# A change to a kernel

A Trainium2 kernel in raw Bass. Each change is traced through the code before it is run; then its result is given, and at the end why.

## The inputs

From the reference program:

~~~python
kernel_name = 'mk_gnn_preln_d2_gnn_r8_4a5d30'
~~~

The reference program's inputs, by name, type and shape:

~~~text
x: float32 [6250, 256]
src: int32 [106250]
dst: int32 [106250]
edge_attr_4: float32 [106250, 4]
edge_attr_8: float32 [106250, 8]
node_vec1: float32 [6250, 1]
L0_gnn_W_sc0: float32 [64, 64]
L0_gnn_W_sc1: float32 [64, 64]
L0_gnn_W_lin1_0: float32 [64, 64]
L0_gnn_W_lin1_1: float32 [64, 64]
L0_gnn_fc_w0: float32 [8, 64]
L0_gnn_fc_w1: float32 [64, 256]
L0_gnn_W_lin2_0: float32 [128, 64]
L0_gnn_W_lin2_1: float32 [128, 64]
L1_gnn_W0: float32 [256, 256]
L1_gnn_al0: float32 [4, 64]
L1_gnn_ar0: float32 [4, 64]
L1_gnn_b0: float32 [256]
L1_gnn_W1: float32 [256, 256]
L1_gnn_al1: float32 [4, 64]
L1_gnn_ar1: float32 [4, 64]
L1_gnn_b1: float32 [256]
~~~

## The kernel

This version passes the check below. Parts that the changes do not touch are left out, as marked.

~~~python
from contextlib import ExitStack
import concourse.bass as bass
from concourse import mybir
F32 = mybir.dt.float32
I32 = mybir.dt.int32
ACT = mybir.ActivationFunctionType
ALU = mybir.AluOpType
AX = mybir.AxisListType
P = 128
N = 6250
E = 106250
D = 256
MUL = 64
HEADS = 4
HF = D // HEADS
NBAS = 8
RN = 64
# ... lines 18 to 22 left out
NW = 128
# ... lines 24 to 50 left out
def allocate(nc, ctx, io):
# ... lines 52 to 54 left out
    def sb(name, shape, dt=F32):
        return ctx.enter_context(nc.sbuf_tensor(name, shape, dt))
# ... lines 57 to 67 left out
    m.nodes = sb("nodes", [P, 5 * NC])
# ... lines 69 to 112 left out
def setup_stage(nc, m):
    io = m.io
    with ExitStack() as ctx:
        def sb(name, shape, dt=F32):
            return ctx.enter_context(nc.sbuf_tensor(name, shape, dt))
        def sem(name):
            return m.sems.enter_context(nc.semaphore(name))
# ... lines 120 to 176 left out
        def _(sp):
# ... lines 178 to 190 left out
            for c in range(2):
                for half in range(2):
                    rows = slice(half * MUL, half * MUL + MUL)
                    at = half * MUL
                    scalar_part = c == 0 and half == 0
                    todo.append((m.lin1[rows, c, at:at + MUL], io["W_lin1_0" if scalar_part else "W_lin1_1"]))
                    todo.append((m.lin1[rows, c, 2 * MUL + at:2 * MUL + at + MUL],
# ... lines 198 to 267 left out
        def _(dve):
# ... lines 269 to 299 left out
            marks["rows"] = count[0]
# ... lines 301 to 336 left out
            marks["table"] = count[0]
# ... lines 338 to 352 left out
            assert (marks["first"], marks["rows"], marks["table"], marks["flags"]) == (
# ... lines 354 to 411 left out
def node_buffers(m):
# ... lines 413 to 423 left out
    b.rows = part(2 * ZW)
# ... lines 425 to 448 left out
def input_stage(nc, m):
    V = nc.vector
    with ExitStack() as ctx:
        def sem(name):
            return m.sems.enter_context(nc.semaphore("in_" + name))
        def ps(name, cols):
            return ctx.enter_context(nc.psum_tensor("in_" + name, [P, cols], F32))
# ... lines 456 to 459 left out
        s_go, s_bn, s_mv, s_sd, s_rs, s_nm, s_h, s_pT, s_hT, s_pO, s_rows, s_skip = [
            sem(n) for n in ("go", "bn", "mv", "sd", "rs", "nm", "h", "pT", "hT", "pO", "rows", "skip")]
# ... lines 462 to 466 left out
        def _(sp):
# ... lines 468 to 473 left out
            def store(n, r):
                u = r % 2
                sp.wait_ge(s_rows, n + 1)
                sp.dma_start(rows_of(m.h_rows, n), tile(b.rows[u])).then_inc(st_rows[u], 16)
# ... lines 478 to 512 left out
        def _(act):
# ... lines 514 to 526 left out
            def copy_hT(n, r):
                act.wait_ge(s_pT, n + 1)
                wait_slot(act, s_pO, n, 2)
                nc.scalar.copy(b.hT[r % 2], pT[r % 2][:]).then_inc(s_hT, 1)
            def rows(n, r):
                u = r % 2
                act.wait_ge(s_skip, n + 1)
                act.wait_ge(st_rows[u], slot_stored(n, u))
                for t in range(2):
                    zs = m.nvec[:, bass.ds(n * 2 + (NT + t), 1)]
                    ins = nc.scalar.activation(tile(b.rows[u])[:, t, :], pO[u][t][:, 0:D], ACT.Copy, scale=zs)
                ins.then_inc(s_rows, 1)
            in_order(act, (0, hidden), (-1, sd), (1, copy_hT), (2, rows))
        @block.tensor
        def _(pe):
# ... lines 542 to 550 left out
            def products(n, r):
                u = r % 2
                pe.wait_ge(s_hT, n + 1)
                wait_slot(pe, s_rows, n, 2)
                for t in range(2):
                    for c in range(2):
                        out = pO[u][t][:, :].rearrange("p (k f) -> p k f", k=2)[:, :, c * P:(c + 1) * P]
                        ins = nc.tensor.matmul(out, b.hT[u][:, c * PB + t * P:c * PB + (t + 1) * P],
                                               m.lin1[:, c, :], start=(c == 0), stop=True, skip_group_check=True)
                ins.then_inc(s_pO, 1)
            in_order(pe, (0, transposes), (1, products))
# ... lines 562 to 567 left out
STAGED = G + NB + 1
def stage_sources(nc, act, m, v, idx, idx_ready):
    g = load_group(act, m, v)
    nc.scalar.copy(idx, m.src[:, bass.ds(g * G, G)]).then_inc(idx_ready, 1)
    return g
def stage_places(nc, act, m, v, g, staged, columns, staged_ready):
    first = load_columns(act, m, v)
    minus_base = m.minus_base[:, bass.ds(v, 1)]
    nc.scalar.activation(staged[:, 0:G], m.dst[:, bass.ds(g * G, G)], ACT.Identity, bias=minus_base)
    nc.scalar.activation(staged[:, G:STAGED], m.first[:, bass.ds(g, 1), :].rearrange("p o k -> p (o k)"), ACT.Relu,
                         bias=minus_base)
    nc.scalar.copy(columns, m.pick_cols[:, bass.ds(first, NW)]).then_inc(staged_ready, 1)
def relative_places(V, rel, staged):
    places = staged[:, 0:G].rearrange("p (j t) -> p j t", j=NB)
    beyond = staged[:, G:G + NB].rearrange("p (j o) -> p j o", o=1).broadcast_to([P, NB, 2])
# ... lines 583 to 587 left out
def picked_nodes(V, pick, columns, staged):
    return V.tensor_scalar(pick, columns, staged[:, G + NB:STAGED], None, ALU.is_equal)
def conv_stage(nc, m):
    V = nc.vector
    UNIT = 4
    BLOCKS = 8
    with ExitStack() as ctx:
        def sem(name):
            return m.sems.enter_context(nc.semaphore("ce_" + name))
        free, free_nodes = [0], [4 * NC]
        def part(width, parts=P, slots=2):
            a = [m.scratch[0:parts, free[0] + u * width:free[0] + (u + 1) * width] for u in range(slots)]
            free[0] += slots * width
            assert free[0] <= SCRATCH
            return a
        def nodes_part(width, slots):
            a = [m.nodes[:, free_nodes[0] + u * width:free_nodes[0] + (u + 1) * width] for u in range(slots)]
            free_nodes[0] += slots * width
            assert free_nodes[0] <= 5 * NC
            return a
        xg = part(UNIT * D, slots=4)
        hots = part(G * 4 * TW)
        hidT = part(GE // 2)
        ea8 = part(GE // 2, 2 * NBAS, 1)[0]
        msg = nodes_part(UNIT * BLOCKS * MUL, 2)
        pick = nodes_part(NW, 2)
        sums = nodes_part(BLOCKS * MUL, 1)[0]
        hot = nodes_part(G * TW, 1)[0]
        columns = part(NW, slots=4)
        harmonics = part(4 * G, slots=4)
        staged = part(STAGED, slots=4)
        rel = part(G, slots=1)[0]
        idx = [a.bitcast(I32) for a in part(G, slots=4)]
        node = Mem()
        node.y = nodes_part(4 * PB, 1)[0]
        node.h = node.y[:, 0:2 * D]
        node.x = nodes_part(2 * D, 1)[0]
        node.hT = part(2 * PB, slots=1)[0]
        node.rows = part(2 * ZW, slots=1)[0]
        node.zero = part(1, slots=1)[0]
        node.stat, node.mv, node.sd, node.rs, node.nm = [part(w, slots=1)[0] for w in (12, 4, 2, 2, 2)]
        ps_w = [ctx.enter_context(nc.psum_tensor(f"ce_w{q}", [P, UNIT, 4, MUL], F32)) for q in range(2)]
        ps_hid = ctx.enter_context(nc.psum_tensor("ce_hid", [P, GE // 2], F32))
        ps_part = ctx.enter_context(nc.psum_tensor("ce_part", [P, BLOCKS * MUL], F32))
        ps_sum = ctx.enter_context(nc.psum_tensor("ce_sum", [P, 4, NW], F32))
        ps_node = ctx.enter_context(nc.psum_tensor("ce_node", [P, 512], F32))
        ea8_in = sem("ea8_in")
        x_in, y_in, s_pX, s_x1, s_bn, s_mv, s_sd, s_rs, s_nm, s_h, s_pT, s_hT, s_pZ, s_rows, st_x1, st_hT, st_rows, dve_go = [
            sem("node_" + n) for n in ("x_in", "y", "pX", "x1", "bn", "mv", "sd", "rs", "nm", "h", "pT", "hT", "pZ", "rows",
                                       "st_x1", "st_hT", "st_rows", "dve_go")]
        node_cols = chunks(m.nodes[:, 0:4 * NC], 4)
        got = [sem(f"gathered{u}") for u in range(4)]
        (sp_done, idx_ready, staged_ready, harmonics_ready, pool_go, hid_ps, hid_ready, w_ready, msg_ready, rel_ready, hot_ready,
         hots_ready, pick_ready, unit_summed, sums_ready, summed, added) = [
            sem(n) for n in ("sp_done", "idx_ready", "staged_ready", "harmonics_ready", "pool_go", "hid_ps", "hid_ready", "w_ready",
                             "msg_ready", "rel_ready", "hot_ready", "hots_ready", "pick_ready", "unit_summed",
                             "sums_ready", "summed", "added")]
        block = ctx.enter_context(nc.Block())
        @block.sync
        def _(sp):
            last_quad = load_last_quad(sp, m)
            def load(v):
                g = load_group(sp, m, v)
                sp.dma_start(ea8, m.io["ea8_t"][bass.ds(g * 2 * NBAS, 2 * NBAS), :]).then_inc(ea8_in, 16)
            def load_x(n, k):
                sp.wait_ge(s_h, k + 1)
                sp.wait_ge(st_x1, k * 16 + 16)
                sp.dma_start(tile(node.x), rows_of(m.x_skip, n)).then_inc(x_in, 16)
            def store_x1(n, k):
                sp.wait_ge(s_x1, k + 1)
                sp.dma_start(rows_of(m.x1_rows, n), tile(node.x)).then_inc(st_x1, 16)
            def store_hT(n, k):
                sp.wait_ge(s_hT, k + 1)
                sp.dma_start(m.hT[0][bass.ds(n, 1), :, :].rearrange("o p n -> (o p) n"), node.hT).then_inc(st_hT, 16)
            def store_rows(n, k):
                sp.wait_ge(s_rows, k * 2 + 4)
                sp.dma_start(rows_of(m.z_rows[0], n), tile(node.rows, ZW)).then_inc(st_rows, 16)
            slot = Mem()
            def step(quad, r, ahead):
                v = quad * 4 + r
                if r == 0:
                    slot.n = load_block(sp, m, quad)
                    load_x(slot.n, quad)
                if ahead >= 2:
                    sp.wait_ge(hid_ps, v + 2)
# ... lines 673 to 681 stand in the diff
                sp.sem_inc(st, 16)
            load(0)
            sp.wait_ge(hid_ps, 1)
            load(1)
            all_steps(sp, last_quad, step)
            first, lead = load_rest(sp, m, last_quad)
            with sp.Fori(first, REAL) as n:
                for part_of in (load_x, store_x1, store_hT, store_rows):
                    part_of(n, n + lead)
            sp.wait_ge(ea8_in, last_quad * 64 + 64).then_inc(sp_done, 1)
            for st in (st_x1, st_hT, st_rows):
                sp.wait_ge(st, (lead + REAL) * 16 + 16).then_inc(sp_done, 1)
        @block.scalar
        def _(act):
            last_quad = load_last_quad(act, m)
            def stage(v, r):
                g = stage_sources(nc, act, m, v, idx[r], idx_ready)
                stage_places(nc, act, m, v, g, staged[r], columns[r], staged_ready)
                nc.scalar.copy(harmonics[r], m.sh[:, bass.ds(g * (4 * G), 4 * G)]).then_inc(harmonics_ready, 1)
            def silu(v, u):
                act.wait_ge(hid_ps, v + 1)
                nc.scalar.activation(hidT[u], ps_hid[:, :], ACT.Silu, scale=NBAS ** -0.5).then_inc(hid_ready, 1)
            def deviation_of(k):
                act.wait_ge(s_mv, k + 1)
                var = node.mv.rearrange("p (t k) -> p t k", k=2)[:, :, 1]
                nc.scalar.activation(node.sd, var, ACT.Sqrt, bias=m.eps[:, 0:1]).then_inc(s_sd, 1)
            def hidden_state(k):
                act.wait_ge(s_nm, k + 1)
                for t in range(2):
                    ins = nc.scalar.activation(tile(node.h)[:, t, :], tile(node.x)[:, t, :], ACT.Relu,
                                               bias=node.nm[:, t:t + 1], scale=node.rs[:, t:t + 1])
                ins.then_inc(s_h, 1)
            def copy_hT(k):
                act.wait_ge(s_pT, k + 2)
                act.wait_ge(st_hT, k * 16 + 16)
                nc.scalar.copy(node.hT, ps_node[:, :]).then_inc(s_hT, 1)
            def rows(k, t):
                act.wait_ge(s_pZ, k * 2 + (t + 1))
                if t == 0:
                    act.wait_ge(st_rows, k * 16 + 16)
# ... lines 722 to 743 stand in the diff
            all_steps(act, last_quad, step)
            first, lead = load_rest(act, m, last_quad)
            with act.Fori(first, REAL) as n:
                k = n + lead
                deviation_of(k)
                hidden_state(k)
                copy_hT(k)
                rows(k, 0)
                rows(k, 1)
        @block.gpsimd
        def _(pool):
            last_quad = load_last_quad(pool, m)
            def step(quad, r, ahead):
                v = quad * 4 + r
                pool.wait_ge(idx_ready, v + 1).then_inc(pool_go, 1)
                for q in range(2):
                    u = (2 * r + q) % 4
                    pool.wait_ge(msg_ready, v * 2 + (q + 1)).then_inc(pool_go, 1)
                    for i in range(UNIT):
                        k = 2 * i + q
                        nc.gpsimd.indirect_dma_start(
                            xg[u][:, i * D:(i + 1) * D], None, m.h_rows,
                            bass.IndirectOffsetOnAxis(ap=idx[r][:, k:k + 1], axis=0)).then_inc(got[u], 16)
            all_steps(pool, last_quad, step)
        @block.tensor
        def _(pe):
            last_quad = load_last_quad(pe, m)
            def hidden(v):
                pe.wait_ge(ea8_in, v * 16 + 16)
                nc.tensor.matmul(ps_hid[:, :], m.fc0[:, :], ea8, start=True, stop=True).then_inc(hid_ps, 1)
            def weights(v, u, q):
                if q == 0:
                    pe.wait_ge(hid_ready, v + 1)
                pe.wait_ge(msg_ready, v * 2 + (q - 1 + UNIT))
                for a in range(2):
                    for half in range(2):
                        rows = slice(half * RN, half * RN + RN)
                        col = (2 * a + q) * P
                        ins = nc.tensor.matmul(ps_w[q][:, 2 * half + a, :, :].rearrange("p k f -> p (k f)"),
                                               hidT[u][rows, col:col + P], m.fc1[rows, :], start=True, stop=True)
                ins.then_inc(w_ready, 1)
            def tile_sums(v, u, q):
                pe.wait_ge(msg_ready, v * 2 + (q + 1 + UNIT))
                if q == 0:
                    pe.wait_ge(hots_ready, v + 1)
                    pe.wait_ge(sums_ready, v + 1)
                for c in range(4):
                    for j in range(NB):
                        k = 2 * j + q
                        blocks = msg[q][:, j * BLOCKS * MUL:(j + 1) * BLOCKS * MUL].rearrange("p (b f) -> p b f", b=BLOCKS)
                        out = ps_part[j * TW:(j + 1) * TW, :].rearrange("p (b f) -> p b f", b=BLOCKS)
                        at = (k * 4 + c) * TW
                        if c == 0:
                            here, these = out[:, 1:BLOCKS:2, :], blocks[:, 0:4, :]
                        else:
                            here, these = out[:, 0:2 * c + 1:2 * c, :], blocks[:, 3 + c:8:4 - c, :]
                        ins = nc.tensor.matmul(here, hots[u][:, at:at + TW], these,
                                               start=(q == 0 and c == 0), stop=(q == 1), skip_group_check=True)
                ins.then_inc(unit_summed, 1)
            def window_sums(v, u):
                pe.wait_ge(sums_ready, v + 2)
                pe.wait_ge(pick_ready, v + 1)
                pe.wait_ge(added, v + 2)
                for c in range(4):
                    ins = nc.tensor.matmul(ps_sum[:, c, :], sums[:, c * P:(c + 1) * P], pick[u],
                                           start=(c == 0), stop=True, skip_group_check=True)
                ins.then_inc(summed, 1)
            def outputs(k):
                y = chunks(node.y, 4)
                pe.wait_ge(y_in, k + 1)
                pe.wait_ge(s_rows, k * 2 + 2)
                for t in range(2):
                    out = ps_node[:, t * D:(t + 1) * D].rearrange("p (b f) -> p b f", b=4)
                    for c in range(4):
                        ins = nc.tensor.matmul(out[:, c, :], y[:, c, t * P:(t + 1) * P], m.lin2[:, min(c, 1), :],
                                               start=(t == 0 and c == 0), stop=True, skip_group_check=True)
                ins.then_inc(s_pX, 1)
            def transposes(k):
                h = tile(node.h)
                pe.wait_ge(s_h, k + 2)
                for c in range(2):
                    for t in range(2):
                        ins = nc.tensor.transpose(ps_node[:, c * PB + t * P:c * PB + (t + 1) * P],
                                                  h[:, t, c * P:(c + 1) * P], m.ident[:])
                ins.then_inc(s_pT, 1)
            def table(k, t):
                pe.wait_ge(s_hT, k + 1)
                if t == 1:
                    pe.wait_ge(s_rows, k * 2 + 3)
                for c in range(2):
                    ins = nc.tensor.matmul(ps_node[:, 0:ZW], node.hT[:, c * PB + t * P:c * PB + (t + 1) * P],
                                           m.wz[0][:, c, :], start=(c == 0), stop=(c == 1))
                ins.then_inc(s_pZ, 1)
            def step(quad, r, ahead):
                v = quad * 4 + r
                u = r % 2
                tile_sums(v, u, 0)
# ... lines 841 to 858 stand in the diff
            pe.sem_inc(s_rows, 2)
            hidden(0)
            weights(0, 0, 0)
            weights(0, 0, 1)
            all_steps(pe, last_quad, step)
            first, lead = load_rest(pe, m, last_quad)
            with pe.Fori(first, REAL) as n:
                k = n + lead
                outputs(k)
                transposes(k)
                table(k, 0)
                table(k, 1)
        @block.vector
        def _(dve):
            last_quad = load_last_quad(dve, m)
            def products(v, r, q, gathered):
                u = (2 * r + q) % 4
                x = xg[u].rearrange("p (i b f) -> p i b f", i=UNIT, b=4)
                out = msg[q].rearrange("p (i b f) -> p i b f", i=UNIT, b=BLOCKS)
                w = ps_w[q]
                dve.wait_ge(unit_summed, v * 2 + (q + 1))
                dve.wait_ge(w_ready, v * 2 + (q + 1))
                dve.wait_ge(got[u], gathered)
                V.tensor_tensor(out[:, :, 0:8:7, :], w[:, :, 0:2, :], x[:, :, 0:1, :].broadcast_to([P, UNIT, 2, MUL]), ALU.mult)
                for k in range(2):
                    ins = V.tensor_tensor(out[:, :, 1 + 3 * k:4 + 3 * k, :], w[:, :, 2 + k:3 + k, :].broadcast_to([P, UNIT, 3, MUL]),
                                          x[:, :, 1:4, :], ALU.mult)
                ins.then_inc(msg_ready, 1)
            def one_hots(v, r):
                dve.wait_ge(staged_ready, v + 1)
                relative_places(V, rel.rearrange("p (j t) -> p j t", j=NB), staged[r]).then_inc(rel_ready, 1)
                picked_nodes(V, pick[r % 2], columns[r], staged[r]).then_inc(pick_ready, 1)
                dve.wait_ge(rel_ready, v + 1)
                one_hots_of(V, m, hot, rel).then_inc(hot_ready, 1)
            def scaled_one_hots(v, r):
                dve.wait_ge(hot_ready, v + 1)
                dve.wait_ge(harmonics_ready, v + 1)
                V.tensor_tensor(hots[r % 2].rearrange("p (k c n) -> p k c n", k=G, c=4),
                                hot.rearrange("p (k o n) -> p k o n", k=G, o=1).broadcast_to([P, G, 4, TW]),
                                harmonics[r].rearrange("p (k c o) -> p k c o", k=G, o=1).broadcast_to([P, G, 4, TW]),
                                ALU.mult).then_inc(hots_ready, 1)
            def add_window(v):
                base = load_base(dve, m, v)
                dve.wait_ge(summed, v + 2)
                dve.wait_ge(added, v + 2)
                cols = m.nodes[:, 0:4 * NC].rearrange("p (c n) -> p c n", c=4)[:, :, bass.ds(base, NW)]
                V.tensor_tensor(cols, cols, ps_sum[:, :, :], ALU.add).then_inc(added, 1)
            def fixed(n, k, windows):
                dve.wait_ge(s_pT, k + 1)
                dve.wait_ge(added, windows).then_inc(dve_go, 1)
                at = node_cols[:, :, bass.ds(n * PB, PB)]
                V.tensor_copy(chunks(node.y, 4), at).then_inc(y_in, 1)
                dve.wait_ge(y_in, k + 1).then_inc(dve_go, 1)
                V.tensor_copy(at[:, 0:3, :], node.zero.rearrange("p (c o) -> p c o", c=1).broadcast_to([P, 3, PB]))
            def state(n, k):
                x = tile(node.x)
                dve.wait_ge(x_in, k * 16 + 16)
                dve.wait_ge(s_pX, k + 1)
                for t in range(2):
                    zc = m.nvec[:, bass.ds(n * 2 + t, 1)]
                    V.scalar_tensor_tensor(x[:, t, 0:MUL], ps_node[:, t * D:t * D + MUL], zc, x[:, t, 0:MUL],
                                           ALU.mult, ALU.add)
                    ins = V.scalar_tensor_tensor(
                        x[:, t, MUL:D].rearrange("p (v c) -> p v c", c=3),
                        ps_node[:, t * D + MUL:(t + 1) * D].rearrange("p (c v) -> p v c", c=3), zc,
                        x[:, t, MUL:D].rearrange("p (v c) -> p v c", c=3), ALU.mult, ALU.add)
                ins.then_inc(s_x1, 1)
                dve.wait_ge(s_x1, k + 1)
                for t in range(2):
                    ins = V.bn_stats(node.stat[:, 6 * t:6 * t + 6], x[:, t, :])
                ins.then_inc(s_bn, 1)
                dve.wait_ge(s_bn, k + 1).then_inc(dve_go, 1)
                for t in range(2):
                    ins = V.bn_aggr(node.mv[:, 2 * t:2 * t + 2], node.stat[:, 6 * t:6 * t + 6])
                ins.then_inc(s_mv, 1)
            def scales(k):
                dve.wait_ge(s_sd, k + 1)
                V.reciprocal(node.rs, node.sd).then_inc(s_rs, 1)
                dve.wait_ge(s_rs, k + 1)
                mean = node.mv.rearrange("p (t k) -> p t k", k=2)[:, :, 0]
                V.scalar_tensor_tensor(node.nm, mean, -1.0, node.rs, ALU.mult, ALU.mult).then_inc(s_nm, 1)
            slot = Mem()
            def step(quad, r, ahead):
                v = quad * 4 + r
# ... lines 943 to 959 stand in the diff
            dve.sem_inc(s_pT, 1)
            dve.sem_inc(msg_ready, UNIT)
            V.memset(ps_sum[:], 0.0).then_inc(added, 1)
            one_hots(0, 0)
            scaled_one_hots(0, 0)
            all_steps(dve, last_quad, step)
            add_window(last_quad * 4 + 3)
            first, lead = load_rest(dve, m, last_quad)
            with dve.Fori(first, REAL) as n:
                k = n + lead
                fixed(n, k, last_quad * 4 + 6)
                state(n, k)
                scales(k)
def gat_stage(nc, m, layer):
    V = nc.vector
    with ExitStack() as ctx:
        def sem(name):
            return m.sems.enter_context(nc.semaphore(f"ge{layer}_" + name))
        def sb(name, shape, dt=F32):
            return ctx.enter_context(nc.sbuf_tensor(f"ge{layer}_" + name, shape, dt))
        def ps(name, shape):
            return ctx.enter_context(nc.psum_tensor(f"ge{layer}_" + name, shape, F32))
        free, free_scratch = [3 * NC], [0]
        def part(width, parts=P):
            a = m.nodes[0:parts, free[0]:free[0] + width]
            free[0] += width
            assert free[0] <= 5 * NC
            return a
        def scratch(width, parts=P):
            a = m.scratch[0:parts, free_scratch[0]:free_scratch[0] + width]
            free_scratch[0] += width
            assert free_scratch[0] <= SCRATCH
            return a
        zg = [part(G * ZW) for r in range(4)]
        hot = [scratch(G * TW) for r in range(4)]
        hots = scratch(G * HEADS * TW)
        hotT = scratch(2 * P)
        selT = scratch(NB * TW)
        pick = [scratch(NW) for u in range(2)]
        columns = [scratch(NW) for r in range(4)]
        staged = [scratch(STAGED) for r in range(4)]
        rel = scratch(G)
        idx = [scratch(G).bitcast(I32) for r in range(4)]
        erw = [scratch(HEADS) for r in range(4)]
        er4 = scratch(NB * HEADS)
        sums = scratch(D + HEADS)
        seg = [scratch(P + 1, LANES) for u in range(2)]
        run = [scratch(2 * LANES, 1) for u in range(2)]
        state = scratch(2 * LANES, 1)
        ends = scratch(2 * P, LANES)
        start_at = scratch(1, LANES)
        top = scratch(P, LANES)
        raw = scratch(TR)
        score = [scratch(LANES) for u in range(2)]
        diff = [scratch(LANES) for u in range(2)]
        ex = [scratch(LANES) for u in range(2)]
        node = Mem()
        node.x, node.h, node.hT, node.skip = [part(2 * PB) for _ in range(4)]
        node.rows = part(2 * ZW)
        node.den = part(PB, HEADS)
        node.zero = part(1)
        fd = [sb(f"fd{u}", [LANES, 1]) for u in range(2)]
        fac = [sb(f"fac{u}", [LANES, 1]) for u in range(2)]
        ps_eT = ps("eT", [LANES, 512])
        ps_hotT = ps("hotT", [P, 512])
        ps_er = ps("er", [P, 512])
        ps_node = ps("node", [P, 512])
        ps_runs = ps("runs", [P, 512])
        ps_part = ps("part", [P, 512])
        ps_sum = [ps(f"sum{u}", [P, 512]) for u in range(2)]
        FAC = 3 * NW
        eT = ps_eT[:, 0:P]
        lv = ps_runs[0:1, 0:2 * LANES]
        ini = ps_runs[0:LANES, 128:130]
        ps_max = ps_runs[:, 256:256 + LANES]
        ps_er4 = ps_hotT[:, 2 * P:2 * P + HEADS]
        (x_in, skip_in, s_max, s_den, s_pR, s_t, s_v, s_neg, s_ex, s_em, s_hT, s_pT, s_pZ, s_rows, st_hT, st_rows) = [
            sem("node_" + n) for n in ("x_in", "skip_in", "max", "den", "pR", "t", "v", "neg", "ex", "em", "hT", "pT", "pZ",
                                       "rows", "st_hT", "st_rows")]
        ROWS = 2 if layer == 0 else 1
        er_in = [sem(f"er_in{r}") for r in range(4)]
        seg_in = [sem(f"seg_in{u}") for u in range(2)]
        got = [sem(f"gathered{r}") for r in range(4)]
        (sp_done, pe_go, idx_ready, staged_ready, pool_go, rel_ready, hot_ready, pick_ready, hotT_ps, hotT_ready, er4_ps, er4_ready,
         er_ready, raw_ready, score_ready, eT_ready, ends_ready, lv_ready, state_ready, ini_ready, init_ready, fwd_ready,
         max_ready, maxT_ready, diff_ready, ex_ready, hots_ready, hots_act_ready, half_summed, part_summed, sums_ready, scaled,
         summed, added) = [
            sem(n) for n in ("sp_done", "pe_go", "idx_ready", "staged_ready", "pool_go", "rel_ready", "hot_ready", "pick_ready",
# ... lines 1048 to 1050 left out
                             "half_summed", "part_summed", "sums_ready", "scaled", "summed", "added")]
# ... lines 1052 to 1061 left out
        def _(sp):
# ... lines 1063 to 1079 left out
            def store_rows(n, k):
                sp.wait_ge(s_rows, k * ROWS + 2 * ROWS)
                if layer == 0:
                    sp.dma_start(rows_of(m.z_rows[1], n), tile(node.rows, ZW)).then_inc(st_rows, 16)
                else:
                    sp.dma_start(rows_of(m.io["out"], n), tile(node.rows)).then_inc(st_rows, 16)
# ... lines 1086 to 1090 left out
            def step(quad, r, ahead):
# ... lines 1092 to 1097 left out
                if ahead >= 4:
                    sp.wait_ge(er4_ps, v + 1)
                    load_er(v + 4, r)
                if ahead >= 2:
# ... lines 1102 to 1123 left out
        def _(act):
            last_quad = load_last_quad(act, m)
            def copy_hotT(v):
                act.wait_ge(hotT_ps, v + 1)
                nc.scalar.copy(hotT, ps_hotT[:, 0:2 * P]).then_inc(hotT_ready, 1)
# ... lines 1129 to 1135 left out
            def rows(k, t):
                act.wait_ge(s_pZ, k * 2 + (t + 1))
                if t == 0:
                    act.wait_ge(st_rows, k * 16 + 16)
                nc.scalar.copy(node.rows[:, t * ZW:(t + 1) * ZW], ps_node[:, 0:ZW]).then_inc(s_rows, 1)
            groups = [stage_sources(nc, act, m, r, idx[r], idx_ready) for r in range(4)]
            for r in range(4):
                stage_places(nc, act, m, r, groups[r], staged[r], columns[r], staged_ready)
            for v in range(2):
                copy_hotT(v)
            def step(quad, r, ahead):
# ... lines 1147 to 1151 left out
                if ahead >= 2:
                    copy_hotT(v + 2)
                if ahead >= 4:
# ... lines 1155 to 1164 left out
                nc.scalar.copy(sums, ps_part[:, 0:D + HEADS]).then_inc(sums_ready, 1)
                if r == 1:
                    exponential(quad)
                if r >= 2 and layer == 0:
                    rows(quad, r - 2)
                if ahead >= 4:
                    act.wait_ge(pick_ready, v + 1)
                    stage_places(nc, act, m, v + 4, group, staged[r], columns[r], staged_ready)
            all_steps(act, last_quad, step)
            first, lead = load_rest(act, m, last_quad)
            with act.Fori(first, REAL) as n:
                k = n + lead
                exponential(k)
                if layer == 0:
                    rows(k, 0)
                    rows(k, 1)
        @block.gpsimd
        def _(pool):
            last_quad = load_last_quad(pool, m)
            def step(quad, r, ahead):
# ... lines 1185 to 1195 left out
        def _(pe):
# ... lines 1197 to 1241 left out
            def tile_sums(v, r, q):
                pe.wait_ge(hots_ready, v * 2 + (q + 1))
                if q == 0:
                    pe.wait_ge(sums_ready, v + 1)
                else:
                    pe.wait_ge(hots_act_ready, v + 1)
                for h in range(HEADS):
                    for j in range(NB):
                        k = 2 * j + q
                        ins = nc.tensor.matmul(ps_part[j * TW:(j + 1) * TW, h * HF:(h + 1) * HF], weighted(k, h),
                                               zg[r][:, k * ZW + h * HF:k * ZW + (h + 1) * HF],
                                               start=(q == 0 and h == 0), stop=(q == 1), skip_group_check=True)
                for j in range(NB):
                    k = 2 * j + q
                    ins = nc.tensor.matmul(ps_part[j * TW:(j + 1) * TW, D:D + HEADS], one_hot(r, k),
                                           lanes(ex[r % 2])[:, k, :], start=False, stop=(q == 1), skip_group_check=True)
                return ins
            def window_sums(v, u):
                pe.wait_ge(sums_ready, v + 2)
                pe.wait_ge(pick_ready, v + 1)
                for c in range(2):
                    nc.tensor.matmul(ps_sum[u][:, c * NW:(c + 1) * NW], sums[:, c * P:(c + 1) * P], pick[u],
                                     start=False, stop=True, skip_group_check=True)
                nc.tensor.matmul(ps_sum[u][0:HEADS, 2 * NW:3 * NW], sums[:, D:D + HEADS], pick[u],
# ... lines 1266 to 1273 left out
            def table(k, t):
                pe.wait_ge(s_hT, k + 2)
                if t == 1:
                    pe.wait_ge(s_rows, k * 2 + 3)
                for c in range(2):
                    ins = nc.tensor.matmul(ps_node[:, 0:ZW], node.hT[:, c * PB + t * P:c * PB + (t + 1) * P],
                                           m.wz[1][:, c, :], start=(c == 0), stop=(c == 1))
                ins.then_inc(s_pZ, 1)
# ... lines 1282 to 1288 left out
            pe.sem_inc(sums_ready, 1)
# ... lines 1290 to 1304 left out
            def step(quad, r, ahead):
                v = quad * 4 + r
                u = r % 2
                if ahead >= 1:
                    line_up(v + 1)
                tile_sums(v, r, 0).then_inc(half_summed, 1)
                if ahead >= 1:
                    hand_back(v + 1)
                if ahead >= 2:
                    spread_er(v + 2)
                if ahead >= 3:
                    block_er(v + 3, (r + 3) % 4, quad * 16 + (16 if r == 0 else 32))
                tile_sums(v, r, 1).then_inc(part_summed, 1)
                if ahead >= 1:
# ... lines 1319 to 1321 left out
                if r >= 2 and layer == 0:
                    table(quad, r - 2)
                if r == 2 and layer == 1:
                    to_rows(quad)
                if ahead >= 3:
                    transpose_hot(v + 3, (r + 3) % 4)
                if ahead >= 2:
# ... lines 1329 to 1333 left out
            with pe.Fori(first, REAL) as n:
                k = n + lead
                spread(k)
                if layer == 0:
                    table(k, 0)
                    table(k, 1)
# ... lines 1340 to 1342 left out
        def _(dve):
# ... lines 1344 to 1346 left out
            def one_hots(v, r):
                dve.wait_ge(staged_ready, v + 1)
                relative_places(V, rel.rearrange("p (q j) -> p j q", j=NB), staged[r]).then_inc(rel_ready, 1)
                V.tensor_tensor(selT.rearrange("p (j n) -> p j n", j=NB),
                                m.drop[:, :].rearrange("p (o n) -> p o n", o=1).broadcast_to([P, NB, TW]),
                                staged[r][:, G:G + NB].rearrange("p (j o) -> p j o", o=1).broadcast_to([P, NB, TW]),
                                ALU.is_equal)
                dve.wait_ge(rel_ready, v + 1)
                one_hots_of(V, m, hot[r], rel).then_inc(hot_ready, 1)
            def node_picks(v, r):
                picked_nodes(V, pick[r % 2], columns[r], staged[r]).then_inc(pick_ready, 1)
# ... lines 1358 to 1363 left out
            def scores(v, r, gathered):
                dve.wait_ge(er_ready, v + 1)
                dve.wait_ge(got[r], gathered)
# ... lines 1367 to 1446 left out
            def output(k):
# ... lines 1448 to 1450 left out
                V.tensor_tensor(node.rows[:, 0:2 * D], ps_node[:, :], node.skip, ALU.add).then_inc(s_rows, 1)
# ... lines 1452 to 1459 left out
            one_hots(0, 0)
            place_er(0)
            one_hots(1, 1)
# ... lines 1463 to 1469 left out
            one_hots(2, 2)
# ... lines 1471 to 1474 left out
            def step(quad, r, ahead):
# ... lines 1476 to 1486 left out
                if ahead >= 1:
# ... lines 1488 to 1497 left out
                if ahead >= 3:
                    one_hots(v + 3, (r + 3) % 4)
                node_picks(v, r)
                if ahead >= 1:
                    into_tiles(v + 1, 1 - u)
                if ahead >= 3:
                    place_er(v + 3)
                if ahead >= 1:
                    finish_tiles(v + 1, 1 - u)
                if ahead >= 2:
# ... lines 1508 to 1510 left out
                if ahead >= 1:
                    differences(v + 1, 1 - u)
                if ahead >= 2:
# ... lines 1514 to 1541 left out
def kernel(**inputs):
# ... lines 1543 to 1546 left out
    def padded(rows, n, fill=0):
        out = np.full((n,) + rows.shape[1:], fill, rows.dtype)
        out[:rows.shape[0]] = rows
# ... lines 1550 to 1577 left out
~~~

## The check

Each version is built for the chip and then run in the instruction-level simulator with its race detector on. The run must end, and the outputs must be finite and agree with the reference within bounds. A version can fail by a data race, a semaphore race, a deadlock, NaN or inf, wrong values, a read of memory that it has not written, or a refusal by the build. The simulator fills memory that was never written with NaN and refuses most reads of bytes that still belong to an earlier tile.

## Change 1, to the kernel above

~~~diff
--- before.py
+++ after.py
@@ -673,9 +673,8 @@
                     load(v + 2)
                 if r == 1:
                     store_x1(slot.n, quad)
-                if r == 2:
+                if r == 3:
                     store_hT(slot.n, quad)
-                if r == 3:
                     store_rows(slot.n, quad)
             sp.sem_inc(s_h, 1)
             for st in (st_x1, st_hT, st_rows):
@@ -722,22 +721,22 @@
                 nc.scalar.copy(node.rows[:, t * ZW:(t + 1) * ZW], ps_node[:, 0:ZW]).then_inc(s_rows, 1)
             def step(quad, r, ahead):
                 v = quad * 4 + r
+                if ahead >= 1:
+                    silu(v + 1, (r + 1) % 2)
+                if r == 2:
+                    deviation_of(quad)
+                if r == 3:
+                    copy_hT(quad)
+                act.wait_ge(unit_summed, v * 2 + 4)
+                nc.scalar.copy(sums, ps_part[:, :]).then_inc(sums_ready, 1)
                 if r == 2:
                     hidden_state(quad)
-                if ahead >= 1:
-                    silu(v + 1, (r + 1) % 2)
-                act.wait_ge(unit_summed, v * 2 + 4)
-                nc.scalar.copy(sums, ps_part[:, :]).then_inc(sums_ready, 1)
-                if r == 1:
-                    deviation_of(quad)
-                if r == 2:
-                    copy_hT(quad)
+                if r == 3:
+                    rows(quad, 0)
+                if ahead >= 4:
+                    stage(v + 4, r)
                 if r == 3:
                     rows(quad, 1)
-                if ahead >= 4:
-                    stage(v + 4, r)
-                if r == 2:
-                    rows(quad, 0)
             for r in range(4):
                 stage(r, r)
             silu(0, 0)
@@ -841,18 +840,18 @@
                 if ahead >= 1:
                     hidden(v + 1)
                     weights(v + 1, 1 - u, 0)
-                if r == 2:
+                if r == 3:
                     transposes(quad)
-                if r == 3:
-                    table(quad, 1)
                 tile_sums(v, u, 1)
                 if ahead >= 1:
                     weights(v + 1, 1 - u, 1)
+                if r == 3:
+                    table(quad, 0)
                 window_sums(v, u)
                 if r == 0:
                     outputs(quad)
-                if r == 2:
-                    table(quad, 0)
+                if r == 3:
+                    table(quad, 1)
             pe.sem_inc(summed, 1)
             pe.sem_inc(sums_ready, 1)
             pe.sem_inc(unit_summed, 2)
@@ -943,17 +942,17 @@
                 gathered = quad * 128 + (r // 2 + 1) * 64
                 if r == 0:
                     slot.n = load_block(dve, m, quad)
+                products(v, r, 0, gathered)
+                if ahead >= 1:
+                    one_hots(v + 1, (r + 1) % 4)
                 if r == 2:
                     scales(quad)
-                products(v, r, 0, gathered)
+                products(v, r, 1, gathered)
                 add_window(v - 1)
                 if r == 0:
                     fixed(slot.n, quad, quad * 4 + 2)
                 if r == 1:
                     state(slot.n, quad)
-                if ahead >= 1:
-                    one_hots(v + 1, (r + 1) % 4)
-                products(v, r, 1, gathered)
                 if ahead >= 1:
                     scaled_one_hots(v + 1, (r + 1) % 4)
             V.memset(node.zero, 0.0)
~~~

### Trace

1. Hunks in order.
- SP: `store_hT` moves from r == 2 to r == 3, before `store_rows`.
- ACT: `silu` leads the step. `deviation_of` moves from r == 1 to r == 2, `hidden_state` goes after the `sums` copy, `copy_hT` moves to r == 3 before that copy, and `rows(0)` and `rows(1)` straddle `stage` at r == 3.
- PE: `transposes` and `table(quad, 0)` move to r == 3, and `table(quad, 1)`, already there, moves behind `window_sums`. They touch `ps_node`, s_pT and s_pZ.
- DVE: `one_hots(v + 1)` moves up behind `products(v, r, 0)`, `scales` follows it, then `products(v, r, 1)`, and only then `add_window(v - 1)`, `fixed` and `state`. They touch `pick`, `rel`, `hot`, `msg` and the window columns of `nodes`.

2. SP, quad 0. `store_hT` needs s_hT >= 1 and `store_rows` needs s_rows >= 4 (2 preset plus two `rows`). Both come from ACT at r == 3. `load(v + 2)` precedes them, so PE's `hidden(v + 1)` at r == 3 is already fed by the load in SP step 2. For quad 1, `copy_hT` waits st_hT >= 32, preset 16 plus one store. This closes.

3. ACT and DVE at r == 2: can they block each other? ACT runs `silu(3)`, then `deviation_of` waits s_mv >= 1 from DVE `state` at r == 1. `silu(3)` needs `hidden(3)`, which follows `tile_sums(2, 0, 0)`; that needs `products(2, 2, 0)`, now ahead of `scales`. DVE `scales` gets s_sd, then products q=1 follows, PE finishes unit 1, ACT copies `sums`, and `hidden_state` finds s_nm. No cycle.

4. Node chain at r == 3. PE `transposes` waits s_h >= k + 2, met by `hidden_state` at r == 2. ACT has issued `silu(v + 1)` before `copy_hT`, so `weights(v + 1, 1 - u, 0)` ahead of `transposes` can pass. `table(k, 0)` waits s_hT >= k + 1. ACT then needs unit_summed 2v + 4, which `tile_sums(v, u, 1)` gives before that table. `rows(0)` gives s_rows 2k + 3 and `table(k, 1)` passes. No cycle.

5. Is `ps_node` reused too early? `transposes` follows s_h, hence `state`'s reads; `table(0)` follows the `copy_hT` read; `table(1)` follows `rows(0)`; `outputs(k + 1)` waits s_rows >= 2k + 4. `node.h` aliases `node.y`: `fixed(k + 1)` waits s_pT >= k + 2, so the transposes have finished reading. All closed by those waits.

6. `add_window` after both products: does PE starve? `window_sums(v - 1)` waits added >= v + 1: 1 from the memset plus v windows, the last added in DVE step v - 1. `products(v, r, 1)` waits unit_summed >= 2v + 2 and w_ready >= 2v + 2, both from PE step v - 1 before its `window_sums`. No hang. `fixed` waits added >= 4 quad + 2, exactly 1 + (v + 1) after `add_window(v - 1)`.

7. `one_hots(v + 1)` writes `pick[(r + 1) % 2]`. Who read that slot last? `window_sums(v - 1, u)` reads `pick[u]` with the same parity. Take v = 1: DVE writes `pick[0]` for window 2 while PE's `window_sums(0, 0)` reads `pick[0]`. Before the change `add_window(0)` came first, with `dve.wait_ge(summed, v + 2)`, i.e. summed >= 2: preset 1 plus `window_sums(0)`. That wait now comes after the write.

8. Does another wait cover it? At v = 1 before the write DVE has passed:
- unit_summed >= 3: preset 2 plus `tile_sums(0, 0, 0)`.
- w_ready >= 3: `weights(1, 1, 0)`, issued before `tile_sums(0, 0, 1)`.
- got[2] >= 64: gathers, gated by idx and msg_ready, not by `summed`.
- staged_ready >= 3: prologue staging.
- summed >= 1, from `add_window(-1)` in step 0: the preset alone.
None reaches `window_sums(0)`, which also waits for ACT's `sums` copy after unit_summed 4. `pick_ready` guards only the read after the write. At a general v the same offsets hold: unit_summed 2v + 1 stops at half 0 of step v - 1.

9. Remaining slots. `hots` for v + 1 is written after products q=1 with unit_summed 2v + 2, so `tile_sums(v - 1)` is complete. `stage(v + 4)` overwrites `staged[r]`, `columns[r]` and `harmonics[r]` after unit_summed 2v + 4, which depends on hots_ready v + 1 and products(v, 1), both behind their readers. `hot` is written and read by DVE alone, with hot_ready for the read and, for the next write, the wait on rel_ready, which `relative_places` raises behind the last read. These close.

10. Forecast: the build and the waits should go through, with no deadlock. The fault is an unordered DVE write of `pick` against PE's read by `window_sums(v - 1)`, first at v = 1 and in each later step with `ahead >= 1`. Wrong sums would be a consequence on some schedules only; the race detector should report the missing order first.

Verdict before the run: it fails with a data race (chance of passing: 4 in 100).

### Result

The version failed with a data race.

~~~text
RaceCondition: Single-core race (core 0)
READ(nodes) without proper synchronization with prior op WRITE(nodes) which is DVE instruction #394, but this READ is only synchronized with DVE instructions through #386.
Prior Instruction I-3581 : DVE TensorScalarPtr out=[dt.float32@nodes_set+30720:[[33280, 128], [1, 128]]] in=[dt.float32@scratch_set+7936:[[9476, 128], [1, 128]], dt.float32@scratch_set+8358:[[9476, 128], [1, 1]]] op0=AluOpType.is_equal reverse0=False op1=AluOpType.bypass reverse1=False apply_transpose=False is_tensor_scalar_addr=False is_scalar_tensor_tensor=False is_tensor_tensor_scan=False negate_second_output=False  update:S[ce_pick_ready]++1
Current Instruction I-2825 :  PE Matmult wait:S[ce_added]>=R[PE_tmp_2784] out=[dt.float32@ce_sum_set:[[512, 128], [1, 128]]] in=[dt.float32@nodes_set+30720:[[33280, 128], [1, 128]], dt.float32@nodes_set+30976:[[33280, 128], [1, 128]]] start_tensor_calc=True stop_tensor_calc=True tile_size=(128, 128) tile_position=(0, 0) 
~~~

## Trying a fix

Steps 7 and 8 found it. Prior I-3581 writes nodes+30720, `pick[0]`, from scratch+7936 and scratch+8358, `columns[2]` and `staged[2]`: window 2's `picked_nodes`. Current I-2825 reads `pick[0]` and `sums` at 30976 in `window_sums`, synchronized only through DVE #386, before write #394.

~~~diff
--- before.py
+++ after.py
@@ -887,7 +887,8 @@
                 dve.wait_ge(staged_ready, v + 1)
                 relative_places(V, rel.rearrange("p (j t) -> p j t", j=NB), staged[r]).then_inc(rel_ready, 1)
-                picked_nodes(V, pick[r % 2], columns[r], staged[r]).then_inc(pick_ready, 1)
                 dve.wait_ge(rel_ready, v + 1)
                 one_hots_of(V, m, hot, rel).then_inc(hot_ready, 1)
+            def node_picks(v, r):
+                picked_nodes(V, pick[r % 2], columns[r], staged[r]).then_inc(pick_ready, 1)
             def scaled_one_hots(v, r):
                 dve.wait_ge(hot_ready, v + 1)
@@ -955,4 +956,5 @@
                     state(slot.n, quad)
                 if ahead >= 1:
+                    node_picks(v + 1, (r + 1) % 4)
                     scaled_one_hots(v + 1, (r + 1) % 4)
             V.memset(node.zero, 0.0)
@@ -961,4 +963,5 @@
             V.memset(ps_sum[:], 0.0).then_inc(added, 1)
             one_hots(0, 0)
+            node_picks(0, 0)
             scaled_one_hots(0, 0)
             all_steps(dve, last_quad, step)
~~~

Each later pick now follows `add_window(v - 1)`, whose wait for summed >= v + 1 covers `window_sums(v - 1)`, the slot's last reader. Its inputs stay safe: `stage` overwrites them only after a chain through the following hots_ready. Every window still raises pick_ready once, and `window_sums(v + 1)` needs it a step later. No buffer grows. A hidden fault in the moved node chain is the main remaining risk, but its printed waits close. Chance of passing: 91 in 100.

The patched version passed the check.

The run confirms that the split removes the reported race and that no second fault shows in the check; the patched version was not run on a chip. The patch cures the fault: within the steps, `node_picks` writes only behind the wait on `summed`. It gives up the early place of the pick, which at r == 0 and r == 1 now also follows `fixed` and `state`.

## Why change 1 failed

A slot of `pick` may be written again only after the matmuls that read it have finished. The rule is in the code: two slots, released by `summed`. Before the change, the `dve.wait_ge(summed, v + 2)` in `add_window(v - 1)` stood ahead of the write and kept it. The Trainium skill's architecture page says that engines run independently and that unsynced access to one memory is a real hazard. A chip could therefore sum with a later window's pick; not run there.

The trace in hindsight. The forecast was right. Steps 7 and 8 decided it and hold: unit_summed 3, w_ready 3 and summed 1 at v = 1 recount correctly. The result shows the write coming before the read, so the wrong sums that step 10 left to some schedules were possible in that order. The patched version keeps the moves of the node chain, the one-hot work except the pick, and the product order, which bears out steps 2 to 6 and 9 in the simulator only. The steps took for granted `all_steps` and `one_hots_of`, whose definitions are left out; the deciding waits and the `pick` slots are printed.

To carry over. When a write to a reused buffer slot is moved earlier in an engine's step, find the wait that proved the slot's previous reader done, and check that it, or another wait that proves the same, still comes before the write.
